# A change to a kernel

A Trainium2 kernel in Tile for eight cores. Each change is traced through the code before it is run; then its result is given, and at the end why.

## The inputs

From the reference program:

~~~python
kernel_name = 'mk_decoder_postln_d1_seqx_r4_0be323'
~~~

The reference program's inputs, by name, type and shape, before any split over the cores:

~~~text
x: bfloat16 [16, 256, 256]
ctx_1024: bfloat16 [16, 256, 256]
L0_attn_A: bfloat16 [256]
L0_attn_B: bfloat16 [256, 256]
L0_attn_W: bfloat16 [256, 256]
L0_attn_b: bfloat16 [256]
L0_xattn_Wq: bfloat16 [256, 256]
L0_xattn_bq: bfloat16 [256]
L0_xattn_Wk: bfloat16 [256, 256]
L0_xattn_bk: bfloat16 [256]
L0_xattn_Wv: bfloat16 [256, 256]
L0_xattn_bv: bfloat16 [256]
L0_xattn_Wo: bfloat16 [256, 256]
L0_xattn_bo: bfloat16 [256]
L0_ffn_router_w1: bfloat16 [256, 128]
L0_ffn_router_w2: bfloat16 [128, 16]
L0_ffn_w1: bfloat16 [16, 256, 512]
L0_ffn_w2: bfloat16 [16, 256, 512]
L0_ffn_w3: bfloat16 [16, 512, 256]
~~~

## The kernel

This version passes the check below. Parts that the changes do not touch are left out, as marked.

~~~python
import numpy as np
import ml_dtypes
from contextlib import ExitStack
from types import SimpleNamespace
import concourse.bass as bass
from concourse import mybir
F32 = mybir.dt.float32
BF16 = mybir.dt.bfloat16
I32 = mybir.dt.int32
ACT = mybir.ActivationFunctionType
ALU = mybir.AluOpType
PSUM = bass.MemoryType.PSUM
WIN = 50
QW = 178
NPM = 5
def input_shard_spec():
    ax = ("core_a", "core_b", "hbm")
    return {"x": (ax, None, None), "ctx_1024": (ax, None, None)}
def _consts():
    pos = np.arange(256, dtype=np.float64)
    inv = 1.0 / 10000.0 ** (np.arange(0, 16, 2) / 16.0)
    fr = pos[None, :] * np.concatenate([inv, inv])[:, None]
    sgn = np.where(np.arange(16) < 8, -1.0, 1.0)[:, None]
    cos, sin = np.cos(fr), np.sin(fr) * sgn
    tabq = np.tile(np.concatenate([cos, sin], 0) / 4.0, (4, 1))
    tabkc = np.tile(cos, (8, 1))
    tabks = np.tile(sin, (8, 1))
# ... lines 28 to 36 left out
    iota = np.tile(np.arange(256)[None, :], (128, 1))
    parts = [np.eye(128), tabq, tabkc, tabks, m0, m1, ex.reshape(128, 256), iota]
    return np.concatenate(parts, 1).astype(ml_dtypes.bfloat16)
def _body(kx, safe):
    with ExitStack() as st:
        tc, nc, ins, out = kx.tc, kx.tc.nc, kx.ins, kx.out
        cb, cf, ti = kx.cb, kx.cf, kx.ti
        PE, DVE, SC, GP = nc.tensor, nc.vector, nc.scalar, nc.gpsimd
        cp = st.enter_context(tc.tile_pool(name="cp", bufs=1))
        wp = st.enter_context(tc.tile_pool(name="wp", bufs=1))
        rp = st.enter_context(tc.tile_pool(name="rp", bufs=2))
        psB = st.enter_context(tc.tile_pool(name="psB", bufs=2, space=PSUM))
        psC = st.enter_context(tc.tile_pool(name="psC", bufs=1, space=PSUM))
        est = ExitStack()
        ps = SimpleNamespace(E=est.enter_context(tc.tile_pool(name="psE", bufs=4, space=PSUM, reuse_waits="tile")))
        def pA2():
            return ps.A.tile([128, 1024], F32, tag="A", name="psA2")
        def pA(dt=F32):
            if ps.E is None:
                v = pA2()[:, 0:512]
            else:
                v = ps.E.tile([128, 512], F32, tag="E", name="psE1")[:]
            return v if dt == F32 else v.bitcast(BF16)
        def pB(dt=F32):
            t = psB.tile([128, 512], F32, tag="B", name="psB1")
            return t[:] if dt == F32 else t[:].bitcast(BF16)
        cd = psC.tile([128, 1024], F32, name="cd")
        def pD(dt=F32):
            v = cd[:, 512:1024]
            return v if dt == F32 else v.bitcast(BF16)
        cbt = cp.tile([128, 1920], BF16, name="cbt")
        def shared(tag, nm, kb=4):
            return cp.tile([128, kb * 512], BF16, tag=tag, name=nm)
        s5 = shared("S5", "xcn")
        xn = s5[:, 0:1024].rearrange("p (a b) -> p a b", a=4)
        cn = s5[:, 1024:2048].rearrange("p (a b) -> p a b", a=4)
        wn = {}
        s1 = shared("S1", "wn1")
        s3 = shared("S3", "wn2")
        s2 = shared("S2", "wtr")
        s4 = shared("S4", "xcT")
        s6 = shared("S6", "vaug")
        s7 = shared("S7", "kqcat", 9)
        def part(t, i, a=2):
            return t[:, i * 512:(i + 1) * 512].rearrange("p (a b) -> p a b", a=a)
        for i, n in enumerate(("L0_attn_B", "L0_attn_W", "L0_xattn_Wq", "L0_xattn_Wk")):
            wn[n] = part(s1, i)
        for i, n in enumerate(("L0_xattn_Wv", "L0_xattn_Wo")):
            wn[n] = part(s3, i)
        rows = cp.tile([1, 6, 256], BF16, name="rows")
        cft = cp.tile([128, 130], F32, name="cft")
        tit = cp.tile([64, 128], I32, name="tit")
        rw1 = cp.tile([128, 2, 128], BF16, name="rw1")
        rw2 = cp.tile([128, 16], BF16, name="rw2")
        def wload(eng, n):
            eng.dma_start(out=wn[n], in_=ins[n][:, :].rearrange("(j p) f -> p j f", p=128))
        def xload(b):
            nc.sync.dma_start(out=xn[:, 2 * b:2 * b + 2, :], in_=ins["x"][b].rearrange("(h p) d -> p h d", p=128))
        xload(0)
        nc.scalar.dma_start(out=cbt[:, 0:128], in_=cb[:, 0:128])
        wload(nc.sync, "L0_attn_B")
        nc.scalar.dma_start(out=cn, in_=ins["ctx_1024"][:, :, :].rearrange("b (h p) d -> p (b h) d", p=128))
        for i, n in enumerate(("L0_attn_A", "L0_xattn_bk", "L0_attn_b", "L0_xattn_bq", "L0_xattn_bv", "L0_xattn_bo")):
            nc.gpsimd.dma_start(out=rows[0:1, i, :], in_=ins[n][:].rearrange("(o d) -> o d", o=1))
        wload(nc.sync, "L0_attn_W")
        xload(1)
        wload(nc.scalar, "L0_xattn_Wk")
        wload(nc.sync, "L0_xattn_Wq")
        nc.scalar.dma_start(out=cbt[:, 128:], in_=cb[:, 128:])
        wload(nc.sync, "L0_xattn_Wv")
        nc.sync.dma_start(out=cft[:], in_=cf[:, :])
        wload(nc.sync, "L0_xattn_Wo")
        nc.sync.dma_start(out=rw1[:], in_=ins["L0_ffn_router_w1"][:, :].rearrange("(j p) f -> p j f", p=128))
        nc.sync.dma_start(out=rw2[:], in_=ins["L0_ffn_router_w2"][:, :])
        nc.sync.dma_start(out=tit[:], in_=ti[:, :])
        wg = []
        for g in range(4):
            wt = wp.tile([128, 12288], BF16, name=f"wt{g}")
            v = (wt[:, 0:4096].rearrange("p (e j f) -> p e j f", e=4, j=2),
                 wt[:, 4096:8192].rearrange("p (e j f) -> p e j f", e=4, j=2),
                 wt[:, 8192:12288].rearrange("p (e j f) -> p e j f", e=4, j=4))
            wg.append(v)
            for t, n in zip(v, ("L0_ffn_w1", "L0_ffn_w2", "L0_ffn_w3")):
                nc.sync.dma_start(out=t, in_=ins[n][g * 4:(g + 1) * 4].rearrange("e (j p) f -> p e j f", p=128))
        o = 128
        ident = cbt[:, 0:128]
        tabq = cbt[:, o:o + 256]; o += 256
        tabkc = cbt[:, o:o + 256]; o += 256
        tabks = cbt[:, o:o + 256]; o += 256
        mask = cbt[:, o:o + 512]; o += 512
        expand = cbt[:, o:o + 256]; o += 256
        iota = cbt[:, o:o + 256]
        identf = cft[:, 0:128]
        ones = cp.tile([1, 256], BF16, name="ones")
        DVE.memset(ones[:], 1.0)
        onec = cp.tile([128, 1], BF16, name="onec")
        DVE.memset(onec[:], 1.0)
        mhalf = cp.tile([128, 2], F32, name="mhalf")
# ... lines 135 to 137 left out
        rw2f = cp.tile([128, 32], F32, name="rw2f")
        DVE.memset(rw2f[:], 0.0)
        nb = cp.tile([64, 2], F32, name="nb")
        DVE.memset(nb[:], 0.0)
        pms = []
        def warm(n, dst=None, src=None):
            wz = cbt[:, 128:640] if src is None else src
            for _ in range(n):
                PE.matmul(cd[:, 0:512] if dst is None else dst, wz[:, 0:128], wz, start=True, stop=True, skip_group_check=True)
        for i in range(NPM):
            pm = cp.tile([128, 1336], BF16, name=f"pm{i}")
            pms.append(pm)
            if i == 0:
                DVE.memset(pm[:, 0:512], 0.0)
            DVE.memset(pm[:].rearrange("p (u x) -> p u x", u=2)[:, :, QW:334], 0.0)
        xT = s4[:, 0:1024].rearrange("p (a b) -> p a b", a=2)
        cT = s4[:, 1024:2048].rearrange("p (a b) -> p a b", a=2)
        def tr_act(src, dst, b, cpy, pool=None):
            p = (pool or pA)(BF16)
            for d in range(2):
                for t in range(2):
                    PE.transpose(p[:, d * 256 + t * 128:d * 256 + (t + 1) * 128], src[:, b * 2 + t, d * 128:(d + 1) * 128], ident)
            cpy(dst[:, :, b * 256:(b + 1) * 256], p[:, 0:512].rearrange("p (d t) -> p d t", d=2))
        def tr_w(n, pool=None):
            p = (pool or pA)(BF16)
            for k in range(2):
                for j in range(2):
                    PE.transpose(p[:, k * 256 + j * 128:k * 256 + (j + 1) * 128], wn[n][:, j, k * 128:(k + 1) * 128], ident)
            return p[:, 0:512]
        flat = lambda t: t.rearrange("p a b -> p (a b)")
        BT = part(s2, 0)
        WT = part(s2, 1)
        cols = cp.tile([128, 10], F32, name="cols")
        bperm = cp.tile([1, 16, 32], BF16, name="bperm")
        bks = cp.tile([1, 16, 16], BF16, name="bks")
        def acols():
            pcol = pD()
            PE.matmul(pcol[:, 0:1], rows[:, 0, 0:128], ones[0:1, 0:1], start=True, stop=True)
            PE.matmul(pcol[:, 1:2], rows[:, 0, 128:256], ones[0:1, 0:1], start=True, stop=True)
            DVE.tensor_copy(cols[:, 0:2], pcol[:, 0:2])
        hT = cp.tile([128, 2, 512], BF16, name="hT")
        def ssm_u(b):
            cs = slice(b * 256, (b + 1) * 256)
            pu = pB()
            for n in range(2):
                for k in range(2):
                    PE.matmul(pu[:, n * 256:(n + 1) * 256], BT[:, k, n * 128:(n + 1) * 128], xT[:, k, cs], start=(k == 0), stop=(k == 1))
            return pu
        def scan(b, pu, ns=(0, 1)):
            cs = slice(b * 256, (b + 1) * 256)
            for n in ns:
                DVE.tensor_tensor_scan(hT[:, n, cs], cols[:, n:n + 1].broadcast_to([128, 256]),
                                       pu[:, n * 256:(n + 1) * 256], 0.0, ALU.mult, ALU.add)
        def rstd_of(mv, nm):
            ve = rp.tile([128, 2], F32, name="ve" + nm, tag="ve")
            r = rp.tile([128, 2], F32, name="rstd" + nm, tag="rstd")
            GP.tensor_scalar(ve[:], mv[:, :, 1], 1e-5, None, ALU.add)
            GP.tensor_tensor(r[:], ve[:], mhalf[:], ALU.pow)
            return r
        x1t = cp.tile([128, 1024], F32, tag="S8", name="x1")
        x1 = x1t[:].rearrange("p (a b) -> p a b", a=4)
        x1T = cp.tile([128, 2, 512], BF16, name="x1T")
        def ln1_a(b):
            py = pB()
            for h in range(2):
                t = 2 * b + h
                pys = py[:, h * 256:(h + 1) * 256]
                PE.matmul(pys, ones[0:1, 0:128], rows[0:1, 2, :], start=(h == 0), stop=False, skip_group_check=True)
                PE.matmul(pys, ident, xn[:, t, :], start=False, stop=False, skip_group_check=True)
            return py
        def ln1_b(b, py):
            mv = rp.tile([128, 2, 2], F32, name="mv1", tag="mv")
            for n in range(2):
                for h in range(2):
                    t = 2 * b + h
                    PE.matmul(py[:, h * 256:(h + 1) * 256], hT[:, n, t * 128:(t + 1) * 128], WT[:, n, :], start=False, stop=(n == 1), skip_group_check=True)
            for h in range(2):
                bs = rp.tile([128, 6], F32, name="bs", tag="bs", bufs=4)
                DVE.bn_stats(bs[:], py[:, h * 256:(h + 1) * 256])
                DVE.bn_aggr(mv[:, h, :], bs[:])
            return py, mv, rstd_of(mv, "1")
        def ln1_x(b, py, mv, r):
            for h in range(2):
                DVE.tensor_scalar(x1[:, 2 * b + h, :], py[:, h * 256:(h + 1) * 256], mv[:, h, 0:1], r[:, h:h + 1], ALU.subtract, ALU.mult)
        def ln1_c(b):
            pt = pB()
            for h in range(2):
                for d in range(2):
                    PE.transpose(pt[:, d * 256 + h * 128:d * 256 + (h + 1) * 128], x1[:, 2 * b + h, d * 128:(d + 1) * 128], identf)
            SC.copy(x1T[:, :, b * 256:(b + 1) * 256], pt.rearrange("p (d t) -> p d t", d=2))
        wkA = s2[:, 1024:1536].rearrange("p (k h i) -> p k h i", k=2, i=16)
        wkB = s2[:, 1536:2048].rearrange("p (k h i) -> p k h i", k=2, i=16)
        wq = cp.tile([128, 2, 16, 32], BF16, name="wq")
        wvT = part(s3, 2)
        woT = part(s3, 3)
        kr = cp.tile([128, 2, 512], BF16, name="kr")
        kcat = s7[:, 0:2048].rearrange("p (a b) -> p a b", a=4)
        qcat = s7[:, 2048:4096].rearrange("p (a b) -> p a b", a=4)
        def prep_k():
            hv = lambda i: rows[:, i, :].rearrange("o (h i) -> o h i", i=16)
            GP.tensor_copy(bks[:, :, 0:8], hv(1)[:, :, 8:16])
            GP.tensor_copy(bks[:, :, 8:16], hv(1)[:, :, 0:8])
            GP.tensor_copy(bperm[:, :, 0:16], hv(3))
            GP.tensor_copy(bperm[:, :, 16:24], hv(3)[:, :, 8:16])
            GP.tensor_copy(bperm[:, :, 24:32], hv(3)[:, :, 0:8])
            srcs = [bperm[:].rearrange("o h i -> o (h i)")[:, g * 128:(g + 1) * 128] for g in range(4)]
            srcs += [rows[:, 1, 0:128], rows[:, 1, 128:256]]
            srcs += [bks[:].rearrange("o h i -> o (h i)")[:, g * 128:(g + 1) * 128] for g in range(2)]
            return srcs
        def kqcols(srcs):
            pc = pD()
            for i, s in enumerate(srcs):
                PE.matmul(pc[:, i:i + 1], s, ones[0:1, 0:1], start=True, stop=True)
            DVE.tensor_copy(cols[:, 2:10], pc[:, 0:8])
        def prep_wk():
            pv = tr_w("L0_xattn_Wk").rearrange("p (k h i) -> p k h i", k=2, i=16)
            SC.copy(wkA, pv)
            SC.copy(wkB[:, :, :, 0:8], pv[:, :, :, 8:16])
            SC.copy(wkB[:, :, :, 8:16], pv[:, :, :, 0:8])
        def prep_q():
            pv = tr_w("L0_xattn_Wq").rearrange("p (k h i) -> p k h i", k=2, i=16)
            SC.copy(wq[:, :, :, 0:16], pv)
            SC.copy(wq[:, :, :, 16:24], pv[:, :, :, 8:16])
            SC.copy(wq[:, :, :, 24:32], pv[:, :, :, 0:8])
        def kproj(b, m):
            cs = slice(b * 256, (b + 1) * 256)
            p = pB() if b else pA()
            for i, wk in enumerate((wkA, wkB)):
                for k in range(2):
                    PE.matmul(p[:, i * 256:(i + 1) * 256], wk[:, k].rearrange("p h i -> p (h i)")[:, m * 128:(m + 1) * 128], cT[:, k, cs], start=(k == 0), stop=(k == 1))
            return p
        def kstt(b, m, p):
            cs = slice(b * 256, (b + 1) * 256)
            t1 = rp.tile([128, 256], BF16, name="t1", tag="t1")
            t2 = rp.tile([128, 256], BF16, name="t2", tag="t2")
            DVE.scalar_tensor_tensor(t1[:], p[:, 0:256], cols[:, 6 + m:7 + m], tabkc, ALU.add, ALU.mult)
            DVE.scalar_tensor_tensor(t2[:], p[:, 256:512], cols[:, 8 + m:9 + m], tabks, ALU.add, ALU.mult)
            DVE.tensor_tensor(kr[:, m, cs], t1[:], t2[:], ALU.add)
        def kexp(b, gg):
            cs = slice(b * 256, (b + 1) * 256)
            p = pB() if b else pA()
            for i in range(2):
                PE.matmul(p[:, i * 256:(i + 1) * 256], expand[:, i * 128:(i + 1) * 128], kr[:, gg, cs], start=True, stop=True)
            SC.copy(kcat[:, gg * 2:gg * 2 + 2, cs], p.rearrange("p (g t) -> p g t", g=2))
        def vproj(b):
            p = pB() if b else pA()
            for h in range(2):
                t = 2 * b + h
                ps = p[:, h * 256:(h + 1) * 256]
                for k in range(2):
                    PE.matmul(ps, cT[:, k, t * 128:(t + 1) * 128], wvT[:, k, :], start=(k == 0), stop=False)
                PE.matmul(ps, ones[0:1, 0:128], rows[0:1, 4, :], start=False, stop=True)
            SC.copy(vaug[:, 2 * b:2 * b + 2, :, 0:16], p.rearrange("p (t h i) -> p t h i", t=2, i=16))
        def qproj(b, gg):
            cs = slice(b * 256, (b + 1) * 256)
            p = pB()
            for i in range(2):
                g = gg * 2 + i
                for k in range(2):
                    PE.matmul(p[:, i * 256:(i + 1) * 256], wq[:, k, g * 4:(g + 1) * 4, :].rearrange("p h i -> p (h i)"), x1T[:, k, cs], start=(k == 0), stop=(k == 1))
            return p
        def qstt(b, gg, p):
            cs = slice(b * 256, (b + 1) * 256)
            for i in range(2):
                g = gg * 2 + i
                DVE.scalar_tensor_tensor(qcat[:, g, cs], p[:, i * 256:(i + 1) * 256], cols[:, 2 + g:3 + g], tabq, ALU.add, ALU.mult)
        attnT = cp.tile([128, 2, 512], BF16, name="attnT")
        pmi = [0]
        mband = bass.AP(tensor=mask.tensor, offset=mask.offset, ap=[mask.ap[0], [0, 2], [334, 2], [1, QW]])
        recs = cp.tile([128, 4, 16], F32, name="recs")
        mneg = cp.tile([128, 512], BF16, name="mneg")
        GP.tensor_scalar(mneg[:], mask, -1.0, 1e9, ALU.add, ALU.mult)
        mnegb = bass.AP(tensor=mneg[:].tensor, offset=mneg[:].offset, ap=[mneg[:].ap[0], [334, 2], [1, QW]])
        if safe:
            mbias = cp.tile([128, 512], F32, name="mbias")
            DVE.tensor_scalar(mbias[:], mask, -1.0, 1e9, ALU.add, ALU.mult)
        def safe_pm(b, i):
            pm = pms[pmi[0] % NPM]
            pmi[0] += 1
            c = b * 256
            for u in range(2):
                j = (i % 2) * 2 + u
                r = slice(32 * j, 32 * j + 32)
                for qt in range(2):
                    S = pA()
                    PE.matmul(S[:, 0:256], qcat[r, i // 2, c + qt * 128:c + (qt + 1) * 128], kcat[r, i // 2, c:c + 256], start=True, stop=True)
                    sm = rp.tile([128, 256], F32, name="sm", tag="smx", bufs=1)
                    mx = rp.tile([128, 1], F32, name="mx", tag="mx")
                    e = rp.tile([128, 256], BF16, name="e", tag="t1")
                    DVE.tensor_tensor(sm[:], S[:, 0:256], mbias[:, qt * 256:(qt + 1) * 256], ALU.add)
                    DVE.tensor_reduce(mx[:], sm[:], mybir.AxisListType.X, ALU.max)
                    DVE.tensor_scalar(mx[:], mx[:], -1.0, None, ALU.mult)
                    SC.activation(e[:], sm[:], ACT.Exp, bias=mx[:, 0:1])
                    pt = pA(BF16)
                    for kt in range(2):
                        PE.transpose(pt[:, kt * 128:(kt + 1) * 128], e[:, kt * 128:(kt + 1) * 128], ident)
                    DVE.tensor_copy(pm[:, u * 668:u * 668 + 512].rearrange("p (k x) -> p k x", k=2)[:, :, qt * 128:(qt + 1) * 128],
                                    pt[:, 0:256].rearrange("p (k x) -> p k x", k=2))
            return pm
        pvb = {}
        def attn(b):
            c = b * 256
            pvs = pvb[b] = [pB(), pB()] if b else [cd[:, 0:512], cd[:, 512:1024]]
            blk = lambda t, w: t.rearrange("p (k w) -> p k w", w=w)[:, :, 0:QW]
            def scores(i):
                sc = pA2()[:]
                warm(1, sc[:, 0:512])
                if b:
                    for u in range(2):
                        PE.matmul(sc[:, u * 512:(u + 1) * 512].rearrange("p (k w) -> p k w", k=2)[:, :, 0:QW], ident, mnegb,
                                  start=True, stop=False, skip_group_check=True)
                for kt in range(2):
                    for u in range(2):
                        j = (i % 2) * 2 + u
                        r = slice(32 * j, 32 * j + 32)
                        PE.matmul(sc[:, u * 512 + kt * 256:u * 512 + kt * 256 + QW], kcat[r, i // 2, c + kt * 128:c + (kt + 1) * 128],
                                  qcat[r, i // 2, c + 78 * kt:c + 78 * kt + QW], start=(b == 0), stop=True, skip_group_check=True)
                return sc
            def softm(sc):
                pm = pms[pmi[0] % NPM]
                pmi[0] += 1
                v = blk(pm[:], 334)
                SC.activation(v, blk(sc, 256), ACT.Exp)
                if not b:
                    v4 = v.rearrange("p (u k) w -> p u k w", u=2)
                    DVE.tensor_tensor(v4, v4, mband, ALU.mult)
                return pm
            def pv(i, pm):
                for u in range(2):
                    h = i * 2 + u
                    for qt in range(2):
                        for kt in range(2):
                            o_ = u * 668 + kt * 256 + qt * 128
                            PE.matmul(pvs[qt][:, h * 32:h * 32 + 17], pm[:, o_:o_ + 128],
                                      vaug[:, b * 2 + kt, h, 0:17], start=(kt == 0), stop=(kt == 1))
            pl = []
            for i in range(8):
                pl.append(safe_pm(b, i) if safe else softm(scores(i)))
                if i >= 2:
                    pv(i - 2, pl[i - 2])
                if i < 7:
                    yield
            pv(6, pl[6])
            pv(7, pl[7])
            yield
        def norm(b):
            c = b * 256
            pvs = pvb[b]
            p = pD(BF16) if b else cd[:, 0:512].bitcast(BF16)
            for qt in range(2):
                rec = recs[:, b * 2 + qt, :]
                at = rp.tile([128, 256], BF16, name="at", tag="at")
                v = pvs[qt].rearrange("p (h w) -> p h w", w=32)
                DVE.reciprocal(rec, v[:, :, 16])
                DVE.tensor_tensor(at[:].rearrange("p (h w) -> p h w", w=16), v[:, :, 0:16],
                                  rec.rearrange("p (h o) -> p h o", o=1).broadcast_to([128, 16, 16]), ALU.mult)
                for d in range(2):
                    PE.transpose(p[:, d * 256 + qt * 128:d * 256 + (qt + 1) * 128], at[:, d * 128:(d + 1) * 128], ident)
            SC.copy(attnT[:, :, c:c + 256], p[:, 0:512].rearrange("p (d t) -> p d t", d=2))
        x2 = cp.tile([128, 4, 256], F32, name="x2")
        x2b = cp.tile([128, 4, 256], BF16, name="x2b")
        def post_a(b):
            x2p = rp.tile([128, 2, 256], F32, name="x2p", tag="x2p")
            mv = rp.tile([128, 2, 2], F32, name="mv2", tag="mv")
            p = pD()
            for h in range(2):
                PE.matmul(p[:, h * 256:(h + 1) * 256], ones[0:1, 0:128], rows[0:1, 5, :], start=(h == 0), stop=False, skip_group_check=True)
            for h in range(2):
                t = 2 * b + h
                for d in range(2):
                    PE.matmul(p[:, h * 256:(h + 1) * 256], attnT[:, d, t * 128:(t + 1) * 128], woT[:, d, :], start=False, stop=(d == 1), skip_group_check=True)
            bss = []
            for h in range(2):
                t = 2 * b + h
                DVE.tensor_tensor(x2p[:, h, :], p[:, h * 256:(h + 1) * 256], x1[:, t, :], ALU.add)
                bs = rp.tile([128, 6], F32, name="bs", tag="bs", bufs=4)
                bss.append(bs)
                if h:
                    DVE.bn_stats(bss[0][:], x2p[:, 0, :])
            DVE.bn_stats(bss[1][:], x2p[:, 1, :])
            for h in range(2):
                DVE.bn_aggr(mv[:, h, :], bss[h][:])
            return x2p, mv, rstd_of(mv, "2")
        def post_b(b, x2p, mv, r):
            for h in range(2):
                t = 2 * b + h
                DVE.tensor_scalar(x2[:, t, :], x2p[:, h, :], mv[:, h, 0:1], r[:, h:h + 1], ALU.subtract, ALU.mult)
                GP.tensor_copy(x2b[:, t, :], x2[:, t, :])
            pt = pD()
            for h in range(2):
                for d in range(2):
                    PE.transpose(pt[:, d * 256 + h * 128:d * 256 + (h + 1) * 128], x2[:, 2 * b + h, d * 128:(d + 1) * 128], identf)
            hi = rp.tile([128, 512], BF16, name="hi", tag="hi")
            SC.copy(hi[:], pt)
            return pt, hi
        def post_c(b, pt, hi):
            lo = rp.tile([128, 512], BF16, name="lo", tag="lo")
            DVE.tensor_tensor(lo[:], pt, hi[:], ALU.subtract)
            return hi, lo
        def router_a(b, hi, lo):
            ph = pD()
            for i, t in enumerate((hi, lo)):
                for k in range(2):
                    PE.matmul(ph[:, 0:256], rw1[:, k, :], t[:, k * 256:(k + 1) * 256], start=(i == 0 and k == 0), stop=(i == 1 and k == 1))
            th = rp.tile([128, 256], F32, name="th", tag="th", bufs=1)
            SC.activation(th[:], ph[:, 0:256], ACT.Tanh, scale=0.5)
            return ph, th
        def router_b(b, ph, th):
            sh = rp.tile([128, 256], F32, name="sh", tag="sh", bufs=1)
            DVE.scalar_tensor_tensor(sh[:], th[:], 1.0, ph[:, 0:256], ALU.add, ALU.mult)
            pl = pD()
            for hf in range(2):
                PE.matmul(pl[hf * 32:hf * 32 + 32, 0:128], rw2f[:], sh[:, hf * 128:(hf + 1) * 128], start=True, stop=True)
            return pl
        def topk(b, pl):
            lv = rp.tile([64, 192], F32, name="lv", tag="lv")
            lw = rp.tile([64, 128], F32, name="lw", tag="lw")
            tk[b] = lv
            DVE.scalar_tensor_tensor(lv[:, 0:128].bitcast(I32), pl[0:64, 0:128].bitcast(I32), -256, tit[:], ALU.bitwise_and, ALU.bitwise_or)
            cur = lv[:, 0:128]
            for r in range(8):
                v = lv[:, 128 + 8 * r:136 + 8 * r]
                DVE.max(v, cur)
                if r < 7:
                    DVE.match_replace(lw[:], v, cur, -3.0e38)
                    cur = lw[:]
                yield
        tk = {}
        def merge(b):
            lv = tk[b]
            M = rp.tile([16, 64], F32, name="M", tag="M")
            h1 = lv[32:48, 128:192]
            rev = bass.AP(tensor=h1.tensor, offset=h1.offset + 63, ap=[h1.ap[0], [-1, 64]])
            DVE.tensor_tensor(M[:], lv[0:16, 128:192], rev, ALU.max)
            ii = rp.tile([16, 64], I32, name="ii", tag="ii")
            idx = rp.tile([16, 64], BF16, name="idx", tag="idx")
            DVE.tensor_scalar(ii[:], M[:].bitcast(I32), 255, None, ALU.bitwise_and)
            DVE.tensor_copy(idx[:], ii[:])
            return M, idx
        def weights(b, M):
            lv = tk[b]
            sc = -0.5 if b else -1.0
            mx = rp.tile([16, 1], F32, name="mx", tag="mx1")
            DVE.tensor_tensor(mx[:], lv[0:16, 128:129], lv[32:48, 128:129], ALU.max)
            DVE.tensor_scalar(nb[0:16, b:b + 1], mx[:], sc, None, ALU.mult)
            DVE.tensor_scalar(nb[32:48, b:b + 1], mx[:], sc, None, ALU.mult)
            eL = rp.tile([64, 128], F32, name="eL", tag="eL", bufs=1)
            eM = rp.tile([16, 64], F32, name="eM", tag="eM", bufs=1)
            fn = ACT.Tanh if b else ACT.Exp
            SC.activation(eM[:], M[:], fn, bias=nb[0:16, b:b + 1], scale=-sc)
            SC.activation(eL[:], lv[:, 0:128], fn, bias=nb[:, b:b + 1], scale=-sc)
            if b:
                dL = rp.tile([64, 128], F32, name="dL", tag="dL", bufs=1)
                for t, n in ((eM, 16), (eL, 64)):
                    d = dL[0:n, 0:t[:].shape[1]]
                    DVE.tensor_scalar(d, t[:], -1.0, 1.0, ALU.mult, ALU.add)
                    DVE.reciprocal(d, d)
                    DVE.scalar_tensor_tensor(t[:], t[:], 1.0, d, ALU.add, ALU.mult)
            Z = rp.tile([64, 1], F32, name="Z", tag="Z")
            S = rp.tile([16, 2], F32, name="S", tag="S")
            DVE.tensor_reduce(S[:, 0:1], eM[:], mybir.AxisListType.X, ALU.add)
            DVE.tensor_reduce(Z[:], eL[:], mybir.AxisListType.X, ALU.add)
            DVE.tensor_tensor(S[:, 1:2], Z[0:16, :], Z[32:48, :], ALU.add)
            DVE.scalar_tensor_tensor(S[:, 0:1], S[:, 1:2], 1e-9, S[:, 0:1], ALU.mult, ALU.add)
            DVE.reciprocal(S[:, 0:1], S[:, 0:1])
            wv = rp.tile([16, 64], BF16, name="wv", tag="wv")
            DVE.tensor_scalar(wv[:], eM[:], S[:, 0:1], None, ALU.mult)
            return wv
# ... lines 506 to 508 left out
        def gather_a(b, idx, eg):
            if eg == 0:
                XTs.append(shared("S1" if b == 0 else "S3", f"XT{b}")[:].rearrange("p (d e c) -> p d e c", d=2, e=16))
                Ps[b] = shared("S5", f"P{b}")[:].rearrange("p (d e c) -> p d e c", d=2, e=16)
            P = Ps[b]
            pi = pD()
            for e in range(8):
                ee = eg * 8 + e
                PE.matmul(pi[:, e * 64:(e + 1) * 64], ident[0:16, ee:ee + 1].broadcast_to([16, 128]), idx[:], start=True, stop=True)
            ib = rp.tile([128, 512], BF16, name="ib", tag="ib", bufs=2)
            SC.copy(ib[:], pi)
            for hf in range(2):
                DVE.tensor_scalar(P[:, hf, eg * 8:(eg + 1) * 8, :].rearrange("p e c -> p (e c)"), ib[:], cft[:, 128 + hf:129 + hf], None, ALU.is_equal)
        def gather_b(b, eg, cps):
            P, XT = Ps[b], XTs[b]
            if b == 0:
                pa = pA2()
            for dt in range(2):
                pg = pB() if b else pa[:, dt * 512:(dt + 1) * 512]
                for hf in range(2):
                    PE.matmul(pg, x2b[:, b * 2 + hf, dt * 128:(dt + 1) * 128],
                              P[:, hf, eg * 8:(eg + 1) * 8, :].rearrange("p e c -> p (e c)"), start=(hf == 0), stop=(hf == 1))
                cps[dt](XT[:, dt, eg * 8:(eg + 1) * 8, :].rearrange("p e c -> p (e c)"), pg)
        def pt_cols(b, idx, wv):
            pc = pD()
            for i, t in enumerate((idx, wv)):
                for par in range(2):
                    PE.matmul(pc[par * 64:(par + 1) * 64, i * 8:(i + 1) * 8], t[:], ident[0:16, par:16:2], start=True, stop=True)
            wc = rp.tile([128, 16], F32, name="wc", tag="wc")
            DVE.tensor_copy(wc[:], pc[:, 0:16])
            PTt = cp.tile([128, 1024], F32, tag="S8", name="PT1")[:].bitcast(BF16) if b else shared("S4", "PT0")[:]
            PTs.append(PTt.rearrange("p (e c) -> p e c", e=8))
            return wc
        def pt_build(b, wc, p_, eng):
            eng.tensor_scalar(PTs[b][:, p_, :], iota, wc[:, p_:p_ + 1], wc[:, 8 + p_:9 + p_], ALU.is_equal, ALU.mult)
        def ffn(b, hooks):
            XT = XTs[b]
# ... lines 546 to 548 left out
            def combine(p_):
                for hf in range(2):
                    PE.matmul(acc[:, hf * 256:(hf + 1) * 256], PTs[b][:, p_, hf * 128:(hf + 1) * 128], Zt[:, p_],
                              start=(p_ == 0 and hf == 0), stop=(p_ == 7), skip_group_check=True)
            def gv(p_):
# ... lines 554 to 563 left out
                sg = rp.tile([128, 512], BF16, name="sg", tag="sg", bufs=3)
                SC.activation(sg[:], pg, ACT.Silu)
                hh = hhs[p_] = rp.tile([128, 8, 64], BF16, name="hh", tag="hh", bufs=3)
# ... lines 567 to 587 left out
        def tail(b, acc):
            chk = b == 0 and not safe
            W = 514 if chk else 512
            fin = cp.tile([128, W], BF16, name=f"fin{b}")
            if chk:
                ok = rp.tile([128, 64], F32, name="ok", tag="ok")
                okc = rp.tile([128, 1], F32, name="okc", tag="okc")
# ... lines 595 to 599 left out
            x3p = rp.tile([128, 2, 256], F32, name="x3p", tag="x2p")
            mv = rp.tile([128, 2, 2], F32, name="mv3", tag="mv")
            for h in range(2):
                DVE.tensor_tensor(x3p[:, h, :], acc[:, h * 256:(h + 1) * 256], x2[:, 2 * b + h, :], ALU.add)
                bs = rp.tile([128, 6], F32, name="bs", tag="bs", bufs=4)
# ... lines 605 to 609 left out
            evt = shared("S7", "every0", 9) if b == 0 else wp.tile([128, 12288], BF16, tag="wt0", name="every1")
            ev = evt[:, 0:8 * W].rearrange("p (r f) -> p r f", r=8)
            with tc.collective(replica_groups=[list(range(8))], shared_outs=[ev], sems=1) as cc:
                (recv,) = cc.sems
                cc.remote_dma_broadcast_einops(ev, fin[:], remote_sem=recv, repeat="R p f -> S p R f")
                cc.wait_inc(recv, 16, acquire=[ev])
            for h, eng in ((0, nc.sync), (1, nc.scalar if b else nc.sync)):
                eng.dma_start(out=out[:, :, :].rearrange("(r b) (h p) d -> b h p r d", r=8, p=128)[b, h],
                              in_=ev[:, :, h * 256:(h + 1) * 256])
            return ev
        def check(ev):
            okr = rp.tile([128, 1], BF16, name="okr", tag="okr")
            DVE.tensor_reduce(okr[:], ev[:, :, 512], mybir.AxisListType.X, ALU.min)
            po = pD()
            PE.matmul(po[0:1, 0:1], okr[:], onec[:], start=True, stop=True)
            DVE.tensor_copy(kx.okn[:], po[0:1, 0:1])
        E = mybir.EngineType
        st.enter_context(tc.manual_schedule(engines={E.PE, E.Activation, E.DVE}))
        step = lambda g: next(g, None)
        wz0 = pms[0][:, 0:512]
        warm(5, None, wz0)
        tr_act(xn, xT, 0, DVE.tensor_copy)
        warm(2, None, wz0)
        DVE.tensor_copy(flat(BT), tr_w("L0_attn_B"))
        acols()
        pu = ssm_u(0)
        SC.copy(flat(WT), tr_w("L0_attn_W"))
        tr_act(cn, cT, 0, SC.copy)
        scan(0, pu)
        tr_act(xn, xT, 1, DVE.tensor_copy)
        py = ln1_a(0)
        srcs = prep_k()
        prep_wk()
        l0 = ln1_b(0, py)
        kqcols(srcs)
        kp0 = kproj(0, 0)
        prep_q()
        kp1 = kproj(0, 1)
        kstt(0, 0, kp0)
        ln1_x(0, *l0)
        kexp(0, 0)
        pw = tr_w("L0_xattn_Wv")
        ln1_c(0)
        SC.copy(flat(wvT), pw)
        kstt(0, 1, kp1)
        q0 = qproj(0, 0)
        q1 = qproj(0, 1)
        qstt(0, 0, q0)
        kexp(0, 1)
        vproj(0)
        tr_act(cn, cT, 1, SC.copy)
        qstt(0, 1, q1)
        pu = ssm_u(1)
        est.close()
        ps.E = None
        ps.A = st.enter_context(tc.tile_pool(name="psA", bufs=2, space=PSUM, reuse_waits="tile"))
        g = attn(0)
        step(g)
        step(g)
        scan(1, pu, (0,))
        step(g)
        scan(1, pu, (1,))
        DVE.tensor_copy(flat(woT), tr_w("L0_xattn_Wo", pB))
        step(g)
        DVE.tensor_scalar(rw2f[:, 0:16], rw2[:], 0.5, None, ALU.mult)
        step(g)
        py = ln1_a(1)
        kp0 = kproj(1, 0)
        kstt(1, 0, kp0)
        step(g)
        step(g)
        step(g)
        l1 = ln1_b(1, py)
        norm(0)
        kp1 = kproj(1, 1)
        ln1_x(1, *l1)
        pa0 = post_a(0)
        ln1_c(1)
        kstt(1, 1, kp1)
        kexp(1, 0)
        q0 = qproj(1, 0)
        warm(4)
        qstt(1, 0, q0)
        pb0 = post_b(0, *pa0)
        q1 = qproj(1, 1)
        kexp(1, 1)
        vproj(1)
        warm(3)
        pc0 = post_c(0, *pb0)
        qstt(1, 1, q1)
        g = attn(1)
        step(g)
        ra0 = router_a(0, *pc0)
        step(g)
        rb0 = router_b(0, *ra0)
        tkg = topk(0, rb0)
        for i in range(6):
            step(g)
            step(tkg)
        step(tkg)
        step(tkg)
        M, idx = merge(0)
        gather_a(0, idx, 0)
        warm(2)
        gather_a(0, idx, 1)
        gather_b(0, 0, (SC.copy, DVE.tensor_copy))
        gather_b(0, 1, (SC.copy, DVE.tensor_copy))
        norm(1)
        wv = weights(0, M)
        wc0 = pt_cols(0, idx, wv)
        pt_build(0, wc0, 0, DVE)
        pt_build(0, wc0, 1, DVE)
        V = SimpleNamespace()
        def h0():
            V.pa = post_a(1)
            for p_ in range(2, 5):
                pt_build(0, wc0, p_, DVE)
        def h1():
            V.pb = post_b(1, *V.pa)
            for p_ in range(5, 8):
                pt_build(0, wc0, p_, DVE)
        def h2():
            V.ra = router_a(1, *post_c(1, *V.pb))
        def h3():
            V.tk = topk(1, router_b(1, *V.ra))
            step(V.tk)
        def rounds(n):
            def f():
                for _ in range(n):
                    step(V.tk)
            return f
        def h5():
            V.M, V.idx = merge(1)
            gather_a(1, V.idx, 0)
        def h6():
            gather_b(1, 0, (SC.copy, SC.copy))
            gather_a(1, V.idx, 1)
        def h7():
            gather_b(1, 1, (SC.copy, SC.copy))
# ... lines 749 to 758 left out
def kernel(tc, ins, outs):
    nc = tc.nc
    cb_np = _consts()
    cb = nc.inline_tensor(cb_np, name="cb")
# ... lines 763 to 766 left out
    cf = nc.inline_tensor(cf_np, name="cf")
    ti = nc.inline_tensor((np.arange(128, dtype=np.int32)[None, :] + 128 * (np.arange(64, dtype=np.int32)[:, None] >= 32)).astype(np.int32), name="ti")
    kx = SimpleNamespace(tc=tc, ins=ins, out=outs[0], cb=cb, cf=cf, ti=ti)
    with tc.tile_pool(name="gp", bufs=1) as gp:
        kx.okn = gp.tile([1, 1], I32, name="okn")
# ... lines 772 to 776 left out
~~~

## The check

Each version is built for the chip and then run in the instruction-level simulator with its race detector on. The run must end, and the outputs must be finite and agree with the reference within bounds. A version can fail by a data race, a semaphore race, a deadlock, NaN or inf, wrong values, a read of memory that it has not written, or a refusal by the build. The simulator fills memory that was never written with NaN and refuses most reads of bytes that still belong to an earlier tile. Tile gives a tile its slot at its first write; tiles of one tag take their slots in the order in which the code first writes them, while other ready work may be reordered; a deadlock over slots is found when the kernel is built.

## Change 1, to the kernel above

~~~diff
--- before.py
+++ after.py
@@ -67,45 +67,51 @@
         cbt = cp.tile([128, 1920], BF16, name="cbt")
         def shared(tag, nm, kb=4):
             return cp.tile([128, kb * 512], BF16, tag=tag, name=nm)
-        s5 = shared("S5", "xcn")
+        s5 = shared("S5", "xn_wo")
         xn = s5[:, 0:1024].rearrange("p (a b) -> p a b", a=4)
-        cn = s5[:, 1024:2048].rearrange("p (a b) -> p a b", a=4)
-        wn = {}
-        s1 = shared("S1", "wn1")
-        s3 = shared("S3", "wn2")
-        s2 = shared("S2", "wtr")
+        s1 = shared("S1", "wbw")
+        s3 = shared("S3", "wkqv")
         s4 = shared("S4", "xcT")
         s6 = shared("S6", "vaug")
         s7 = shared("S7", "kqcat", 9)
-        def part(t, i, a=2):
-            return t[:, i * 512:(i + 1) * 512].rearrange("p (a b) -> p a b", a=a)
-        for i, n in enumerate(("L0_attn_B", "L0_attn_W", "L0_xattn_Wq", "L0_xattn_Wk")):
-            wn[n] = part(s1, i)
-        for i, n in enumerate(("L0_xattn_Wv", "L0_xattn_Wo")):
-            wn[n] = part(s3, i)
+        def part(t, i, n=1):
+            return t[:, i * 512:(i + n) * 512].rearrange("p (a b) -> p a b", a=2)
+        BT, WT = part(s1, 0), part(s1, 1)
+        wkAB = s1[:, 1024:2048].rearrange("p (w k c) -> p w k c", w=2, k=2)
+        wqT = part(s3, 0)
+        wvT, woT = part(s3, 2), part(s5, 2)
+        xT, cT = part(s4, 0, 2), part(s4, 2, 2)
         rows = cp.tile([1, 6, 256], BF16, name="rows")
         cft = cp.tile([128, 130], F32, name="cft")
         tit = cp.tile([64, 128], I32, name="tit")
         rw1 = cp.tile([128, 2, 128], BF16, name="rw1")
         rw2 = cp.tile([128, 16], BF16, name="rw2")
-        def wload(eng, n):
-            eng.dma_start(out=wn[n], in_=ins[n][:, :].rearrange("(j p) f -> p j f", p=128))
-        def xload(b):
-            nc.sync.dma_start(out=xn[:, 2 * b:2 * b + 2, :], in_=ins["x"][b].rearrange("(h p) d -> p h d", p=128))
-        xload(0)
+        ident = cbt[:, 0:128]
+        def loadT(dst, src, nr):
+            if not safe:
+                nc.sync.dma_start_transpose(out=dst, in_=src)
+                return
+            for r in range(nr // 128):
+                nat = rp.tile([128, 256], BF16, name="nat", tag="t1")
+                nc.sync.dma_start(out=nat[:], in_=src[r * 128:(r + 1) * 128, :])
+                p = pA(BF16)
+                for j in range(2):
+                    PE.transpose(p[:, j * 128:(j + 1) * 128], nat[:, j * 128:(j + 1) * 128], ident)
+                DVE.tensor_copy(dst[:, :, r * 128:(r + 1) * 128], p[:, 0:256].rearrange("p (j r) -> p j r", j=2))
         nc.scalar.dma_start(out=cbt[:, 0:128], in_=cb[:, 0:128])
-        wload(nc.sync, "L0_attn_B")
-        nc.scalar.dma_start(out=cn, in_=ins["ctx_1024"][:, :, :].rearrange("b (h p) d -> p (b h) d", p=128))
+        nc.scalar.dma_start(out=xn, in_=ins["x"][:, :, :].rearrange("b (h p) d -> p (b h) d", p=128))
+        nc.scalar.dma_start(out=cbt[:, 128:], in_=cb[:, 128:])
+        nc.scalar.dma_start(out=cft[:], in_=cf[:, :])
         for i, n in enumerate(("L0_attn_A", "L0_xattn_bk", "L0_attn_b", "L0_xattn_bq", "L0_xattn_bv", "L0_xattn_bo")):
             nc.gpsimd.dma_start(out=rows[0:1, i, :], in_=ins[n][:].rearrange("(o d) -> o d", o=1))
-        wload(nc.sync, "L0_attn_W")
-        xload(1)
-        wload(nc.scalar, "L0_xattn_Wk")
-        wload(nc.sync, "L0_xattn_Wq")
-        nc.scalar.dma_start(out=cbt[:, 128:], in_=cb[:, 128:])
-        wload(nc.sync, "L0_xattn_Wv")
-        nc.sync.dma_start(out=cft[:], in_=cf[:, :])
-        wload(nc.sync, "L0_xattn_Wo")
+        loadT(xT, ins["x"][:, :, :].rearrange("b t d -> (b t) d"), 512)
+        loadT(BT, ins["L0_attn_B"][:, :], 256)
+        loadT(WT, ins["L0_attn_W"][:, :], 256)
+        loadT(cT, ins["ctx_1024"][:, :, :].rearrange("b t d -> (b t) d"), 512)
+        loadT(wkAB[:, 0], ins["L0_xattn_Wk"][:, :], 256)
+        loadT(wqT, ins["L0_xattn_Wq"][:, :], 256)
+        loadT(wvT, ins["L0_xattn_Wv"][:, :], 256)
+        loadT(woT, ins["L0_xattn_Wo"][:, :], 256)
         nc.sync.dma_start(out=rw1[:], in_=ins["L0_ffn_router_w1"][:, :].rearrange("(j p) f -> p j f", p=128))
         nc.sync.dma_start(out=rw2[:], in_=ins["L0_ffn_router_w2"][:, :])
         nc.sync.dma_start(out=tit[:], in_=ti[:, :])
@@ -119,7 +125,6 @@
             for t, n in zip(v, ("L0_ffn_w1", "L0_ffn_w2", "L0_ffn_w3")):
                 nc.sync.dma_start(out=t, in_=ins[n][g * 4:(g + 1) * 4].rearrange("e (j p) f -> p e j f", p=128))
         o = 128
-        ident = cbt[:, 0:128]
         tabq = cbt[:, o:o + 256]; o += 256
         tabkc = cbt[:, o:o + 256]; o += 256
         tabks = cbt[:, o:o + 256]; o += 256
@@ -150,23 +155,6 @@
             if i == 0:
                 DVE.memset(pm[:, 0:512], 0.0)
             DVE.memset(pm[:].rearrange("p (u x) -> p u x", u=2)[:, :, QW:334], 0.0)
-        xT = s4[:, 0:1024].rearrange("p (a b) -> p a b", a=2)
-        cT = s4[:, 1024:2048].rearrange("p (a b) -> p a b", a=2)
-        def tr_act(src, dst, b, cpy, pool=None):
-            p = (pool or pA)(BF16)
-            for d in range(2):
-                for t in range(2):
-                    PE.transpose(p[:, d * 256 + t * 128:d * 256 + (t + 1) * 128], src[:, b * 2 + t, d * 128:(d + 1) * 128], ident)
-            cpy(dst[:, :, b * 256:(b + 1) * 256], p[:, 0:512].rearrange("p (d t) -> p d t", d=2))
-        def tr_w(n, pool=None):
-            p = (pool or pA)(BF16)
-            for k in range(2):
-                for j in range(2):
-                    PE.transpose(p[:, k * 256 + j * 128:k * 256 + (j + 1) * 128], wn[n][:, j, k * 128:(k + 1) * 128], ident)
-            return p[:, 0:512]
-        flat = lambda t: t.rearrange("p a b -> p (a b)")
-        BT = part(s2, 0)
-        WT = part(s2, 1)
         cols = cp.tile([128, 10], F32, name="cols")
         bperm = cp.tile([1, 16, 32], BF16, name="bperm")
         bks = cp.tile([1, 16, 16], BF16, name="bks")
@@ -211,6 +199,8 @@
                 for h in range(2):
                     t = 2 * b + h
                     PE.matmul(py[:, h * 256:(h + 1) * 256], hT[:, n, t * 128:(t + 1) * 128], WT[:, n, :], start=False, stop=(n == 1), skip_group_check=True)
+            return py, mv
+        def ln1_s(b, py, mv):
             for h in range(2):
                 bs = rp.tile([128, 6], F32, name="bs", tag="bs", bufs=4)
                 DVE.bn_stats(bs[:], py[:, h * 256:(h + 1) * 256])
@@ -219,17 +209,22 @@
         def ln1_x(b, py, mv, r):
             for h in range(2):
                 DVE.tensor_scalar(x1[:, 2 * b + h, :], py[:, h * 256:(h + 1) * 256], mv[:, h, 0:1], r[:, h:h + 1], ALU.subtract, ALU.mult)
+        def ln1_xa(b, py, mv, r):
+            nmr = rp.tile([128, 2], F32, name="nmr", tag="nmr")
+            GP.tensor_tensor(nmr[:], mv[:, :, 0], r[:], ALU.mult)
+            GP.tensor_scalar(nmr[:], nmr[:], -1.0, None, ALU.mult)
+            for h in range(2):
+                SC.activation(x1[:, 2 * b + h, :], py[:, h * 256:(h + 1) * 256], ACT.Identity, bias=nmr[:, h:h + 1], scale=r[:, h:h + 1])
         def ln1_c(b):
-            pt = pB()
+            pt = pB() if b else pA()
             for h in range(2):
                 for d in range(2):
                     PE.transpose(pt[:, d * 256 + h * 128:d * 256 + (h + 1) * 128], x1[:, 2 * b + h, d * 128:(d + 1) * 128], identf)
             SC.copy(x1T[:, :, b * 256:(b + 1) * 256], pt.rearrange("p (d t) -> p d t", d=2))
-        wkA = s2[:, 1024:1536].rearrange("p (k h i) -> p k h i", k=2, i=16)
-        wkB = s2[:, 1536:2048].rearrange("p (k h i) -> p k h i", k=2, i=16)
-        wq = cp.tile([128, 2, 16, 32], BF16, name="wq")
-        wvT = part(s3, 2)
-        woT = part(s3, 3)
+        def swap(w, eng):
+            a, b_ = (w[:, i].rearrange("p k (h i) -> p k h i", i=16) for i in range(2))
+            eng.tensor_copy(b_[:, :, :, 0:8], a[:, :, :, 8:16])
+            eng.tensor_copy(b_[:, :, :, 8:16], a[:, :, :, 0:8])
         kr = cp.tile([128, 2, 512], BF16, name="kr")
         kcat = s7[:, 0:2048].rearrange("p (a b) -> p a b", a=4)
         qcat = s7[:, 2048:4096].rearrange("p (a b) -> p a b", a=4)
@@ -249,22 +244,12 @@
             for i, s in enumerate(srcs):
                 PE.matmul(pc[:, i:i + 1], s, ones[0:1, 0:1], start=True, stop=True)
             DVE.tensor_copy(cols[:, 2:10], pc[:, 0:8])
-        def prep_wk():
-            pv = tr_w("L0_xattn_Wk").rearrange("p (k h i) -> p k h i", k=2, i=16)
-            SC.copy(wkA, pv)
-            SC.copy(wkB[:, :, :, 0:8], pv[:, :, :, 8:16])
-            SC.copy(wkB[:, :, :, 8:16], pv[:, :, :, 0:8])
-        def prep_q():
-            pv = tr_w("L0_xattn_Wq").rearrange("p (k h i) -> p k h i", k=2, i=16)
-            SC.copy(wq[:, :, :, 0:16], pv)
-            SC.copy(wq[:, :, :, 16:24], pv[:, :, :, 8:16])
-            SC.copy(wq[:, :, :, 24:32], pv[:, :, :, 0:8])
         def kproj(b, m):
             cs = slice(b * 256, (b + 1) * 256)
             p = pB() if b else pA()
-            for i, wk in enumerate((wkA, wkB)):
+            for i, wk in enumerate((wkAB[:, 0], wkAB[:, 1])):
                 for k in range(2):
-                    PE.matmul(p[:, i * 256:(i + 1) * 256], wk[:, k].rearrange("p h i -> p (h i)")[:, m * 128:(m + 1) * 128], cT[:, k, cs], start=(k == 0), stop=(k == 1))
+                    PE.matmul(p[:, i * 256:(i + 1) * 256], wk[:, k, m * 128:(m + 1) * 128], cT[:, k, cs], start=(k == 0), stop=(k == 1))
             return p
         def kstt(b, m, p):
             cs = slice(b * 256, (b + 1) * 256)
@@ -275,7 +260,7 @@
             DVE.tensor_tensor(kr[:, m, cs], t1[:], t2[:], ALU.add)
         def kexp(b, gg):
             cs = slice(b * 256, (b + 1) * 256)
-            p = pB() if b else pA()
+            p = pB() if b else (pD() if gg else pA())
             for i in range(2):
                 PE.matmul(p[:, i * 256:(i + 1) * 256], expand[:, i * 128:(i + 1) * 128], kr[:, gg, cs], start=True, stop=True)
             SC.copy(kcat[:, gg * 2:gg * 2 + 2, cs], p.rearrange("p (g t) -> p g t", g=2))
@@ -290,7 +275,7 @@
             SC.copy(vaug[:, 2 * b:2 * b + 2, :, 0:16], p.rearrange("p (t h i) -> p t h i", t=2, i=16))
         def qproj(b, gg):
             cs = slice(b * 256, (b + 1) * 256)
-            p = pB()
+            p = pB() if b else pA()
             for i in range(2):
                 g = gg * 2 + i
                 for k in range(2):
@@ -335,14 +320,12 @@
                                     pt[:, 0:256].rearrange("p (k x) -> p k x", k=2))
             return pm
         pvb = {}
-        def attn(b):
+        def attn(b, modes):
             c = b * 256
-            pvs = pvb[b] = [pB(), pB()] if b else [cd[:, 0:512], cd[:, 512:1024]]
             blk = lambda t, w: t.rearrange("p (k w) -> p k w", w=w)[:, :, 0:QW]
             def scores(i):
                 sc = pA2()[:]
-                warm(1, sc[:, 0:512])
-                if b:
+                if modes[i] == "E":
                     for u in range(2):
                         PE.matmul(sc[:, u * 512:(u + 1) * 512].rearrange("p (k w) -> p k w", k=2)[:, :, 0:QW], ident, mnegb,
                                   start=True, stop=False, skip_group_check=True)
@@ -351,18 +334,21 @@
                         j = (i % 2) * 2 + u
                         r = slice(32 * j, 32 * j + 32)
                         PE.matmul(sc[:, u * 512 + kt * 256:u * 512 + kt * 256 + QW], kcat[r, i // 2, c + kt * 128:c + (kt + 1) * 128],
-                                  qcat[r, i // 2, c + 78 * kt:c + 78 * kt + QW], start=(b == 0), stop=True, skip_group_check=True)
+                                  qcat[r, i // 2, c + 78 * kt:c + 78 * kt + QW], start=(modes[i] != "E"), stop=True, skip_group_check=True)
                 return sc
-            def softm(sc):
+            def softm(sc, i):
                 pm = pms[pmi[0] % NPM]
                 pmi[0] += 1
                 v = blk(pm[:], 334)
                 SC.activation(v, blk(sc, 256), ACT.Exp)
-                if not b:
+                if modes[i] != "E":
                     v4 = v.rearrange("p (u k) w -> p u k w", u=2)
-                    DVE.tensor_tensor(v4, v4, mband, ALU.mult)
+                    (GP if modes[i] == "P" else DVE).tensor_tensor(v4, v4, mband, ALU.mult)
                 return pm
             def pv(i, pm):
+                if i == 0:
+                    pvb[b] = [pB(), pB()] if b else [cd[:, 0:512], cd[:, 512:1024]]
+                pvs = pvb[b]
                 for u in range(2):
                     h = i * 2 + u
                     for qt in range(2):
@@ -372,7 +358,7 @@
                                       vaug[:, b * 2 + kt, h, 0:17], start=(kt == 0), stop=(kt == 1))
             pl = []
             for i in range(8):
-                pl.append(safe_pm(b, i) if safe else softm(scores(i)))
+                pl.append(safe_pm(b, i) if safe else softm(scores(i), i))
                 if i >= 2:
                     pv(i - 2, pl[i - 2])
                 if i < 7:
@@ -627,94 +613,91 @@
         st.enter_context(tc.manual_schedule(engines={E.PE, E.Activation, E.DVE}))
         step = lambda g: next(g, None)
         wz0 = pms[0][:, 0:512]
-        warm(5, None, wz0)
-        tr_act(xn, xT, 0, DVE.tensor_copy)
-        warm(2, None, wz0)
-        DVE.tensor_copy(flat(BT), tr_w("L0_attn_B"))
+        warm(6, None, wz0)
         acols()
-        pu = ssm_u(0)
-        SC.copy(flat(WT), tr_w("L0_attn_W"))
-        tr_act(cn, cT, 0, SC.copy)
-        scan(0, pu)
-        tr_act(xn, xT, 1, DVE.tensor_copy)
-        py = ln1_a(0)
+        pu0 = ssm_u(0)
+        pu1 = ssm_u(1)
+        scan(0, pu0)
+        scan(1, pu1)
         srcs = prep_k()
-        prep_wk()
-        l0 = ln1_b(0, py)
+        swap(wkAB, GP)
+        wq = cp.tile([128, 2, 16, 32], BF16, name="wq")
+        wq4 = wqT.rearrange("p k (h i) -> p k h i", i=16)
+        SC.copy(wq[:, :, :, 0:16], wq4)
+        SC.copy(wq[:, :, :, 16:24], wq4[:, :, :, 8:16])
+        SC.copy(wq[:, :, :, 24:32], wq4[:, :, :, 0:8])
+        py0 = ln1_a(0)
+        py0 = ln1_b(0, py0)
+        l0 = ln1_s(0, *py0)
         kqcols(srcs)
         kp0 = kproj(0, 0)
-        prep_q()
         kp1 = kproj(0, 1)
+        py1 = ln1_a(1)
+        py1 = ln1_b(1, py1)
         kstt(0, 0, kp0)
         ln1_x(0, *l0)
         kexp(0, 0)
-        pw = tr_w("L0_xattn_Wv")
         ln1_c(0)
-        SC.copy(flat(wvT), pw)
         kstt(0, 1, kp1)
         q0 = qproj(0, 0)
         q1 = qproj(0, 1)
         qstt(0, 0, q0)
+        vproj(0)
+        qstt(0, 1, q1)
         kexp(0, 1)
-        vproj(0)
-        tr_act(cn, cT, 1, SC.copy)
-        qstt(0, 1, q1)
-        pu = ssm_u(1)
         est.close()
         ps.E = None
         ps.A = st.enter_context(tc.tile_pool(name="psA", bufs=2, space=PSUM, reuse_waits="tile"))
-        g = attn(0)
-        step(g)
-        step(g)
-        scan(1, pu, (0,))
-        step(g)
-        scan(1, pu, (1,))
-        DVE.tensor_copy(flat(woT), tr_w("L0_xattn_Wo", pB))
-        step(g)
         DVE.tensor_scalar(rw2f[:, 0:16], rw2[:], 0.5, None, ALU.mult)
-        step(g)
-        py = ln1_a(1)
+        g = attn(0, "DDDDDDDD")
+        step(g)
+        step(g)
+        l1 = ln1_s(1, *py1)
+        step(g)
         kp0 = kproj(1, 0)
+        step(g)
+        ln1_xa(1, *l1)
+        step(g)
         kstt(1, 0, kp0)
-        step(g)
-        step(g)
-        step(g)
-        l1 = ln1_b(1, py)
-        norm(0)
+        ln1_c(1)
         kp1 = kproj(1, 1)
-        ln1_x(1, *l1)
-        pa0 = post_a(0)
-        ln1_c(1)
-        kstt(1, 1, kp1)
+        step(g)
         kexp(1, 0)
         q0 = qproj(1, 0)
-        warm(4)
+        step(g)
+        kstt(1, 1, kp1)
+        step(g)
         qstt(1, 0, q0)
+        kexp(1, 1)
+        norm(0)
+        q1 = qproj(1, 1)
+        g = attn(1, "DPDDPDDD")
+        step(g)
+        pa0 = post_a(0)
+        qstt(1, 1, q1)
+        vproj(1)
+        step(g)
         pb0 = post_b(0, *pa0)
-        q1 = qproj(1, 1)
-        kexp(1, 1)
-        vproj(1)
-        warm(3)
+        step(g)
         pc0 = post_c(0, *pb0)
-        qstt(1, 1, q1)
-        g = attn(1)
         step(g)
         ra0 = router_a(0, *pc0)
         step(g)
         rb0 = router_b(0, *ra0)
+        step(g)
         tkg = topk(0, rb0)
-        for i in range(6):
-            step(g)
+        step(tkg)
+        step(g)
+        step(tkg)
+        step(g)
+        for _ in range(6):
             step(tkg)
-        step(tkg)
-        step(tkg)
         M, idx = merge(0)
         gather_a(0, idx, 0)
-        warm(2)
+        norm(1)
         gather_a(0, idx, 1)
         gather_b(0, 0, (SC.copy, DVE.tensor_copy))
         gather_b(0, 1, (SC.copy, DVE.tensor_copy))
-        norm(1)
         wv = weights(0, M)
         wc0 = pt_cols(0, idx, wv)
         pt_build(0, wc0, 0, DVE)
~~~

### Trace

**Step 1. The hunks in order.**
- Head: `s5` becomes `"xn_wo"`, and `cn`, `s2` and `wn` go. `BT`, `WT` and `wkAB` sit in `s1`; `wqT` and `wvT` in `s3`; `xT` and `cT` in `s4`; `woT` moves to `part(s5, 2)`.
- Loads: `loadT` uses `dma_start_transpose` on sync, or in `safe` a plain load plus PE transpose through tag `"t1"` and `pA`.
- `ident` moves up; `tr_act`, `tr_w` and `flat` go.
- `ln1_b` is split into `ln1_b` and `ln1_s`; `ln1_xa` (GP and ACT, tag `"nmr"`) is new; `ln1_c(0)` uses `pA`.
- `prep_wk` and `prep_q` go; `swap` is new; `kproj` indexes `wkAB`.
- `kexp(0,1)` takes `pD`, and `qproj(0,·)` takes `pA`.
- `attn` takes `modes`, `pvb` is set at `pv(0)`, and the mask multiply may run on GP.
- The main sequence is reordered: `norm(1)` now lies between the two `gather_a(0, ...)` calls.

**Step 2. Layout of the transposed loads.** Old `tr_w` put `wn[n][:, j, k*128:(k+1)*128]` transposed at column `k*256 + j*128`. That is element [p, k, r] = W[r, k*128+p].
In `loadT` the safe branch writes `dst[:, :, r*128:(r+1)*128]` from `p[:, j*128...]`, giving dst[p, j, row] = src[row, j*128+p], the same layout. For `xT` there are 512 rows and a destination of [128, 2, 512], matching old `tr_act`.
The Trainium skill's DMA page asks for HWDGE issue, a 2-byte dtype, an SBUF destination and partitions in multiples of 16. Sync, bf16 tiles and 128 partitions satisfy these. All the transposes leave on the one sync queue, so the warning about two transposing streams is not met within this kernel. How the builder splits a 3-D destination is not printed.

**Step 3. Widths.** `wkAB = s1[:, 1024:2048]` is 2·2·256 = 1024 columns. `part(s4, 0, 2)` is 1024 columns viewed as [2, 512]. `wvT` covers s3 columns 1024:1536. `woT` covers s5 columns 1024:1536, and `xn` covers 0:1024, so they are disjoint. One 4 KiB tile disappears, so space only falls.

**Step 4. New operands.** `swap(wkAB, GP)` and the GP mask multiply touch only SBUF. `ln1_xa` gives GP `mv` and `r`, both SBUF, while ACT reads `py` from PSUM with `[128,1]` scale and bias. GP never meets PSUM. The bias is -mean·rstd and the scale is rstd, so the result equals (y - mean)·rstd. The halves swapped into `wkAB[:, 1]` are written from `wkAB[:, 0]` before `kproj` reads them.

**Step 5. The pB slots around `kp1`.** With two buffers the tiles come as py0, py1, kp0, ln1_c's pt, kp1, kexp's p, then q0. Could q0 have to wait for `kp1`? `kp1` is read by `kstt(1, 1, kp1)`, which is traced after `q0 = qproj(1, 0)` and a further `step(g)`.
That step puts scores on PE behind q0, and a mode "D" mask multiply on DVE ahead of the `kstt`. If q0 were bound to kp1's slot, PE would wait for DVE, DVE for the exponent, and the exponent for scores behind q0. However, kexp's p is freed by `SC.copy(kcat...)` alone, so a free-pool choice lets q0 take that slot. This stays possible, not certain.

**Step 6. `pvb` timing.** `pvb[b]` is made at `pv(0)`, the third trip. For b = 1 that follows `qstt(1, 1, q1)` and `vproj(1)`, whose pB tiles have their consumers traced earlier. For b = 0 it is `cd`. `kexp(0, 1)` through `pD` is copied out before `attn(0)` starts writing `cd[:, 512:1024]`, and Tile orders the overlap. `norm(0)` has completed in trace order before `post_a(0)` reuses `pD`. This closes at the tracked accesses to `cd`.

**Step 7. Who still reads the shared tags when they are reused?** The later tiles include `XT0` in S1, `XT1` in S3, `P0` and `P1` in S5, `PT0` in S4 and `every0` in S7.
- S1: the last readers are `WT` in `ln1_b(1)` and `wkAB` in `kproj(1,1)`, both before `gather_a(0, idx, 0)`. This is in order.
- S3: `wvT` is last read in `vproj(1)`, before `XT1`. This is in order.
- S4: `cT` is last read in `vproj(1)`, before `pt_cols(0)`. This is in order.
- S5: `xn` is last read in `ln1_a(1)`. But `woT` also lives there now. Its readers are `post_a(0)` and `post_a(1)`, through `attnT[:, d, ...], woT[:, d, :]`.

**Step 8. Where does `post_a(1)` fall against P0's first write?** `gather_a(0, idx, 0)` runs `Ps[b] = shared("S5", f"P{b}")` and then writes it with `DVE.tensor_scalar(P[:, hf, 0:8, :]..., ALU.is_equal)`. The pool is `cp`, `bufs=1`, so S5 has one slot. P0 receives that slot at this DVE write, and only after `s5` is released, which needs every accessor of `s5`.
`post_a(1)` is called in `h0`, which is defined after `wc0 = pt_cols(0, idx, wv)` and uses `wc0`. It also needs `attnT` columns 256:512 from `norm(1)`, itself traced after that `gather_a`. So the last reader of the old tile follows the first writer of the new one.

**Step 9. Can another order rescue it?** `tc.manual_schedule(engines={E.PE, E.Activation, E.DVE})` fixes trace order on the three engines involved.
DVE: P0's first `is_equal` write waits for the release of `s5`. The release waits for the PE matmuls of `post_a(1)`. On PE those come after `gather_b(0, 0, ...)`, whose operand is `P[:, hf, ...]`, which needs that same DVE write. On DVE, `norm(1)`'s `reciprocal` also stands behind the blocked write, and `post_a(1)` needs its result.
The cycle closes through both PE and DVE, with no increment from outside. Previously `woT` was in S3, reused only by `XT1` in `gather_a(1)`, which follows `post_a(1)`, so this cycle is new. It arises with `safe` on or off, since neither branch changes where `woT` lives.

**Step 10. Left-out lines.** `ffn` and the end of `_body` are partly hidden, but no position of the hook call can put `h0` ahead of the printed `gather_a(0, idx, 0)`. Any hidden use of the removed names cannot be judged.

**Step 11. Weighing.** The layout, engine and width checks close. The q0 slot in Step 5 is a possible second cycle of the same kind. The S5 cycle is certain on every schedule: one slot, held by `woT` until `post_a(1)`, is demanded by P0 before it. A deadlock over slots is found when the kernel is built, so the forecast is a deadlock reported there, before any simulated value exists.

Verdict before the run: it deadlocks (chance of passing: 3 in 100).

### Result

The version deadlocked.

~~~text
concourse.bass_interp.DeadlockException: Deadlock detected!
Tile P0_729 (needed by I-740, InstTensorScalarPtr from kernel.py::507) is waiting for a slot of tag 'S5' of pool 'cp' (bufs=1); all of that tag's slots are held by xn_wo_118.
If the tiles on a line above must be live at the same time, raise bufs= for their tag or give some of them another tag.
Core 0, ins I-741, InstTensorScalarPtr from kernel.py::507 deadlocked waiting for instruction I-740, InstTensorScalarPtr from kernel.py::507 to start in instruction I-741
Core 0, ins I-743, InstReciprocal from kernel.py::377 deadlocked waiting for instruction I-741, InstTensorScalarPtr from kernel.py::507 to start in instruction I-743
Core 0, ins I-744, InstTensorTensor from kernel.py::378 deadlocked waiting for instruction I-743, InstReciprocal from kernel.py::377 to complete in instruction I-744
Core 0, ins I-745, InstMatmult from kernel.py::381 deadlocked waiting for instruction I-744, InstTensorTensor from kernel.py::378 to complete in instruction I-745
Core 0, ins I-746, InstMatmult from kernel.py::381 deadlocked waiting for instruction I-744, InstTensorTensor from kernel.py::378 to complete in instruction I-746
Core 0, ins I-746, InstMatmult from kernel.py::381 deadlocked waiting for instruction I-745, InstMatmult from kernel.py::381 to start in instruction I-746
Core 0, ins I-748, InstReciprocal from kernel.py::377 deadlocked waiting for instruction I-744, InstTensorTensor from kernel.py::378 to start in instruction I-748
Core 0, ins I-749, InstTensorTensor from kernel.py::378 deadlocked waiting for instruction I-748, InstReciprocal from kernel.py::377 to complete in instruction I-749
Core 0, ins I-749, InstTensorTensor from kernel.py::378 deadlocked waiting for instruction I-744, InstTensorTensor from kernel.py::378 to start in instruction I-749
Core 0, ins I-750, InstMatmult from kernel.py::381 deadlocked waiting fo
~~~

## Trying a fix

Steps 8 and 9 hold: `P0_729` at I-740 is `gather_a`'s `is_equal`, `xn_wo_118` holds S5 for `post_a(1)`, and I-743 is `norm(1)`'s reciprocal. The message is cut. `woT` needs a tile reused after `post_a(1)`: S3's free last quarter, next written as `XT1`.

~~~diff
--- before.py
+++ after.py
@@ -80,5 +80,5 @@
         wkAB = s1[:, 1024:2048].rearrange("p (w k c) -> p w k c", w=2, k=2)
         wqT = part(s3, 0)
-        wvT, woT = part(s3, 2), part(s5, 2)
+        wvT, woT = part(s3, 2), part(s3, 3)
         xT, cT = part(s4, 0, 2), part(s4, 2, 2)
         rows = cp.tile([1, 6, 256], BF16, name="rows")
~~~

S5 is then last read in `ln1_a(1)`, ahead of P0. S3 columns 1536:2048 are free, and `XT1` is first written in `h6`, after `post_a(1)` in `h0`. No space is added. The message names only S5, beyond the q0 of Step 5, so that cycle is unlikely. What remains is unproven: the transposing loads, GP's mask multiply, and `ln1_xa`'s rounding before the top-k choice. Chance of passing: 82 in 100.

The patched version passed the check.

The run confirms that S3 can hold `woT` and that Step 5's q0 order builds; the patched version was not run on a chip. The patch removes the fault and gives up only the placement of `woT` in S5: the operand is back in the last quarter of S3, where it stood before the change. The transposing loads, `ln1_xa` and GP's mask multiply passed only as part of the whole; none was tested alone.

## Why change 1 failed

A later tile of a tag with `bufs=1` takes its slot only after every read and write of the earlier tile. The rule comes from Tile's slot-at-first-write behaviour and the message. Before the change `woT` stood in S3, whose next tile is first written in `gather_b(1, 0, ...)`, after `post_a(1)`. S5 held only `xn` and `cn`, both read before `gather_a(0, idx, 0)`.

On a chip. The build stops while the instructions are being ordered, so no program exists and nothing reaches a chip.

The trace in hindsight. Steps 8 and 9 decided it and hold.

Step 3's "so space only falls" leaves out the new tag `"nmr"`, which adds two [128, 2] F32 buffers, 16 bytes per partition before padding. Whether a left-out line still gives a tile tag S2 is not printed, so the net is not shown.

Step 5's doubt about q0's slot is settled: the patched version has the same order there and builds. Step 2 left the builder's handling of the 3-D transpose destination open; the patched version keeps that call and passes. Step 10 left hidden uses of the removed names open; the patched version has the same left-out lines and passes, so none of them breaks it.

To carry over. When a live operand is moved into a tile of a shared tag with `bufs=1`, find the tag's next tile and check that no use of the operand has to wait for that tile's first write, whether through data, through other waits or through the order that a manual schedule fixes on an engine.
